# A change to a kernel

A Trainium2 kernel in raw Bass for eight cores. Each change is traced through the code before it is run; then its result is given, and at the end why.

## The inputs

From the reference program:

~~~python
kernel_name = 'mk_adaln_d1_jaxref_r8_c58ec4'
~~~

The reference program's inputs, by name, type and shape, before any split over the cores:

~~~text
L0_attn_x: float32 [8, 512, 128]
L0_attn_wq: float32 [1024, 128]
L0_attn_wk: float32 [1024, 128]
L0_attn_wv: float32 [1024, 128]
L0_attn_wo: float32 [128, 1024]
L0_ffn_g_shared: float32 [128]
L0_ffn_W1_s: float32 [2, 128, 512]
L0_ffn_b1_s: float32 [2, 512]
L0_ffn_W2_s: float32 [2, 512, 128]
L0_ffn_b2_s: float32 [2, 128]
L0_ffn_g_routed: float32 [128]
L0_ffn_W1_r: float32 [8, 128, 512]
L0_ffn_b1_r: float32 [8, 512]
L0_ffn_W2_r: float32 [8, 512, 128]
L0_ffn_b2_r: float32 [8, 128]
L0_ffn_centroids: float32 [128, 8]
L0_c: float32 [8, 128]
L0_wmod: float32 [128, 768]
~~~

## The kernel

This version passes the check below. Parts that the changes do not touch are left out, as marked.

~~~python
from contextlib import ExitStack
import concourse.bass as bass
from concourse import mybir
F32 = mybir.dt.float32
F32R = mybir.dt.float32r
ACT = mybir.ActivationFunctionType
ALU = mybir.AluOpType
AX = mybir.AxisListType
CORES = 8
P = 128
SEQ, C = 512, 128
CHUNKS, DH = 16, 64
PAIRS = CHUNKS // 2
GT = SEQ // CHUNKS
NPOS = GT * CHUNKS
GROUPS = SEQ // GT
QUADS, GQ = SEQ // P, P // GT
IT = NPOS // P
KQ = GQ * IT
TILES = QUADS * KQ
E_S, E_R, HID = 2, 8, 512
E = E_S + E_R
HT = HID // P
TOPK = 2
EPS_LN = 1e-5
EPS_RMS = float(2.0 ** -23)
EULER = 2.718281828459045
RING_S, RING_T, RING_P = 3, 2, 6
RING_H, RING_G, RING_Y, RING_W = 2, 4, 5, 2
EARLY = 7
T_LAG = 5
QK_AT, V_AT, Y_AT = ((1, 3, 8, 11), (0, 3, 8, 11), (0, 3, 8, 11)), ((6, 14), (6, 14), (6, 14)), (12, 14, 15, 15)
QK_OUT, QK_LO, V_OUT = 0, 1, 0
PV_AT = (13, 13, 13, 13, 17, 17, 17, 17)
O_AT = 18
TAIL, LAST_TAIL = 32, 77
LAST_PV, LAST_O, LAST_Y = (69, 73), 74, 77
LAST = 97
HALF_SEQ = SEQ // 2
E_HALVED = 6
HALF_TWO = (0, HALF_SEQ)
UNITS = ([(e, h, t, HALF_SEQ) for t in HALF_TWO for e in range(E_HALVED) for h in range(HT)]
         + [(e, h, 0, SEQ) for e in range(E_HALVED, E - 1) for h in range(HT)]
         + [(E - 1, h, t, HALF_SEQ) for t in HALF_TWO for h in range(HT)])
NU, NA = len(UNITS), E_HALVED * HT
MOD_AT, MOD_STEP, WARM, KEEP_WARM = 2, 2, 6, 1
SPLIT_PLAN = ((9, 33), (34, 38), (39, 43), (44, 45), (46, 48), (49, 51), (52, 53), (54, 56), (68, 73), (82, 83), (84, 88))
SPLIT_SLOTS = [k for first, last in SPLIT_PLAN for k in range(first, last)]
COPY_BEHIND = (1, 2, 5)
FIRST_V_AT, X_AT, Z_AT = (2, 5), 2, 10
GAINS_AT, CENT_AT = (9, 11, 13, 15, 18, 20, 23, 25), 17
A_AT = (66, 67, 69, 72, 74, 76, 76, 77, 77, 77, 78, 78, 78, 79, 79, 79, 82, 82, 82, 82, 85, 85, 87, 88, 89, 90, 91,
        91, 94, 94, 94, 95, 96)
ROUTE_STEP = 13
W2_LAG, END = 4, 9
GATES_AT = 31
SUMS = 1 + E_R
SUM_AT = (34, 48, 51, 52, 53, 56, 63, 64, 69, 71)
FRONT_AT, BACK_AT = (68, 69), 72
ACC_AT = (51, 53, 56, 58, 59)
def end_of(n):
    e = min(n + 1, E - 1)
    return max(u for u in range(NU) if UNITS[u][0] == e and (n != SUMS - 1 or UNITS[u][2] == 0))
def sum_of(e):
    return max(0, e - E_S + 1)
def chain(eng, sem):
    seen = [0]
    def link(ins):
        seen[0] += 1
        ins.then_inc(sem, 1)
        eng.wait_ge(sem, seen[0])
    return link
def program(nc, dram):
    with ExitStack() as ctx:
        sem = lambda name: ctx.enter_context(nc.semaphore(name))
        sb = lambda name, shape, dt=F32: ctx.enter_context(nc.sbuf_tensor("t_" + name, shape, dt))
        psum = lambda name: ctx.enter_context(nc.psum_tensor(name, [P, 512], F32))
        ident, lower = sb("ident", [P, P]), sb("lower", [P, E_R, E_R])
        x, hT, hTq = sb("x", [P, QUADS, C]), sb("hT", [P, QUADS, P]), sb("hTq", [P, QUADS, P])
        mod = sb("mod", [P, 4, C])
        modT = sb("modT", [P, 3])
        unH, unL = sb("unH", [P, SEQ], F32R), sb("unL", [P, SEQ], F32R)
        wq, wk, wv, wo = (sb(name, [P, CHUNKS * DH]) for name in ("wq", "wk", "wv", "wo"))
        raw = sb("raw", [P, RING_W, 2, HID])
        b1, b2T, cent, g2 = sb("b1", [P, E * HT]), sb("b2T", [P, E]), sb("cent", [P, E_R]), sb("g2", [P, 2])
# ... lines 86 to 88 left out
        cT, ec = sb("cT", [P, 1]), sb("ec", [P, 1])
        wmod = raw[:].rearrange("p r k n -> p (r k n)")[:, 0:6 * C]
        stats, mv, rstd = sb("stats", [P, 6]), sb("mv", [P, QUADS, 2]), sb("rstd", [P, QUADS])
        sign, signT = sb("sign", [P, 2, C]), sb("signT", [P, 1])
        Q, KH, KL = (sb(name, [P, 2, GQ, NPOS], F32R) for name in ("Q", "KH", "KL"))
        V = sb("V", [P, 2, GQ, IT, DH])
        prob = sb("prob", [P, RING_P, NPOS])
        PT = sb("PT", [P, GQ, IT, NPOS])
        O = sb("O", [P, PAIRS, P])
        nmax, den, rden = (sb(name, [P, RING_P]) for name in ("nmax", "den", "rden"))
        xq, uq, unq, gu = (sb(name, [P, C]) for name in ("xq", "uq", "unq", "gu"))
        sq, scB = unq, gu
        mv2, rstd2, ms, rr, inv = sb("mv2", [P, 2]), sb("rstd2", [P, 1]), sb("ms", [P, 1]), sb("rr", [P, 1]), sb("inv", [P, 1])
        euler, minus_half = sb("euler", [P, E_R]), sb("minus_half", [P, 1])
        neg_logit, score = sb("neg_logit", [P, QUADS, E_R]), sb("score", [P, QUADS, E_R])
        total, rank, gate = sb("total", [P, 1]), sb("rank", [P, E_R]), sb("gate", [P, QUADS, E_R])
        higher, same = sb("higher", [P, E_R, E_R]), sb("same", [P, E_R, E_R])
        gT = sb("gT", [P, SEQ])
        gates = nc.dram_tensor("gates", (E_R, SEQ), F32, kind="Internal").ap()
        GH, GL = KH[:, 1], KL[:, 1]
        acc = PT[:, 3, 3, :]
        def part(n):
            return PT[:, n // IT, n % IT, :]
        w_late = (Q[:, 0], KH[:, 0], KL[:, 0])
        W_PARTS = ("w1H", "w1L", "w2H", "w2L")
        def weights(name, e):
            return w_early[name][:, e, :] if e < EARLY else w_late[e - EARLY][:, W_PARTS.index(name), :]
        bank_s = [psum("bank_s%d" % i) for i in range(RING_S)]
        bank_t = [psum("bank_t%d" % i) for i in range(RING_T)]
        bank_o, bank_qkv, bank_yu = psum("bank_o"), psum("bank_qkv"), psum("bank_yu")
        VW = IT * DH
        ps_y, ps_u = bank_yu[:, 0:C], bank_yu[:, C:2 * C]
        first_k, first_q = (bank_s[0], bank_s[1], bank_s[2], bank_qkv), (bank_yu, bank_o)
        first_v = (bank_t[1][:, 0:VW], bank_t[1][:, VW:2 * VW], bank_o[:, 0:VW], bank_o[:, VW:2 * VW])
        ps_mod, ps_modT, ps_z = bank_yu, bank_t[1][:, 0:2 * P], (bank_t[0], bank_t[0], bank_o, bank_o)
        bank_h, bank_y = (bank_s[0], bank_s[1]), (bank_t[0], bank_t[1], bank_o, bank_s[2], bank_qkv)
        bank_x, bank_back = bank_yu, (bank_yu, bank_t[0])
        c_loaded, small_loaded = sem("c_loaded"), sem("small_loaded")
        wmod_loaded = [sem("wmod_loaded%d" % i) for i in range(2)]
        x_loaded = [sem("x_loaded%d" % q) for q in range(QUADS)]
        wk_loaded = [sem("wk_loaded%d" % i) for i in range(2)]
        wq_loaded, hq_ready, wv_loaded, wo_loaded = sem("wq_loaded"), sem("hq_ready"), sem("wv_loaded"), sem("wo_loaded")
        expert_loaded = [sem("expert_loaded%d" % i) for i in range(RING_W)]
        const_ready, zero_ready, exp_c, silu_ready, modT_done, modT_ready, mod_done, mod_out, wo_ready = map(sem, (
            "const_ready", "zero_ready", "exp_c", "silu_ready", "modT_done", "modT_ready", "mod_done", "mod_out", "wo_ready"))
        mv_ready, rstd_ready, z_ready, zT_done, h_ready = map(sem, (
            "mv_ready", "rstd_ready", "z_ready", "zT_done", "h_ready"))
        first_k_done, qk_done, part_hi, part_lo, k_copied, v_done, first_v_ready, v_ready = map(sem, (
            "first_k_done", "qk_done", "part_hi", "part_lo", "k_copied", "v_done", "first_v_ready", "v_ready"))
        s_done, max_done, exp_done, rden_done, p_scaled, t_done, t_out, pv_done, o_dve, o_act, y_done = map(sem, (
            "s_done", "max_done", "exp_done", "rden_done", "p_scaled", "t_done", "t_out", "pv_done", "o_dve", "o_act",
            "y_done"))
        x_new, mv2_ready, rstd2_ready, u_ready, ms_ready, rr_ready, un_ready, x_out = map(sem, (
            "x_new", "mv2_ready", "rstd2_ready", "u_ready", "ms_ready", "rr_ready", "un_ready", "x_out"))
        unT_done, un_hi, un_lo, logit_done, logit_out, score_exp, cent_ready = map(sem, (
            "unT_done", "un_hi", "un_lo", "logit_done", "logit_out", "score_exp", "cent_ready"))
        w_split, h_done, g_ready, g_hi, g_lo, w2_done, y_gated, acc_done = map(sem, (
            "w_split", "h_done", "g_ready", "g_hi", "g_lo", "w2_done", "y_gated", "acc_done"))
        gate_ready, gT_done, gT_out, gate_out, back_done, res_ready, stored = map(sem, (
            "gate_ready", "gT_done", "gT_out", "gate_out", "back_done", "res_ready", "stored"))
        gates_stored, gate_loaded = sem("gates_stored"), [sem("gate_loaded%d" % i) for i in range(2)]
        dve_chain, pool_chain = sem("dve_chain"), sem("pool_chain")
        HALF = (slice(0, DH), slice(DH, P))
        def wait(eng, s, count):
            if count > 0:
                eng.wait_ge(s, count)
        def by_group(rows, bank):
            return bank[rows, :].rearrange("p (c g t) -> p c g t", c=4, g=GQ)
        def into_groups(buf, rows, par, half, odd):
            v = buf[rows, par, :, :].rearrange("p g (c o t) -> p o c g t", o=2, t=GT)
            return v[:, odd, 4 * half:4 * half + 4]
        def o_half(m, p, odd):
            slot = (2 * p + m) % GQ
            return (O[HALF[odd], :, slot * GT:(slot + 1) * GT],
                    bank_o[HALF[m], :].rearrange("p (c o t) -> p o c t", o=2, t=GT)[:, odd])
        def qk_bank(quad, f):
            return first_q[f - 2] if quad == 0 else bank_qkv
        def v_bank(quad, slot):
            return first_v[slot] if quad == 0 else bank_qkv[:, slot % 2 * VW:(slot % 2 + 1) * VW]
        def tail_quad(k, offset):
            if k == LAST_TAIL + offset:
                return QUADS - 1
            q, r = divmod(k - TAIL - offset, KQ)
            return q if r == 0 and 0 <= q < QUADS - 1 else None
        def out_pair(k):
            if k == LAST_O:
                return GROUPS // 2 - 1
            p, r = divmod(k - O_AT, 8)
            return p if r == 0 and 0 <= p < GROUPS // 2 - 1 else None
        def units_at(k):
            return [u for u, at in enumerate(A_AT) if at == k]
        def y_bank(s, t0):
            return bank_y[(s + (s == SUMS - 1 and t0 > 0)) % RING_Y]
        def g_buffer(u):
            return prob[:, (TILES + u % RING_G) % RING_P, 0:UNITS[u][3]]
        LATE_UNITS = range(len(A_AT), NU + END)
        def pe_qk(pe, quad, f):
            w, half = (wk, wq)[f // 2], f % 2
            if quad == 0:
                pe.wait_ge(wq_loaded, 16)
            else:
                if quad > 1 or f > 1:
                    pe.wait_ge(v_ready, GQ * (quad - 1) + f - f % 2)
                if f % 2:
                    pe.wait_ge(part_lo, 2 * (4 * quad + f))
            pe.wait_ge(*((h_ready, quad + 1) if f < 2 else (hq_ready, quad + 1)))
            for c in range(4):
                pair = 4 * half + c
                mm = pe.matmul(qk_bank(quad, f)[:, c * P:(c + 1) * P], w[:, pair * P:(pair + 1) * P], (hT, hTq)[f // 2][:, quad, :],
                               start=True, stop=True)
            mm.then_inc(qk_done, 1)
        def pe_first_k(pe, n):
            half, odd = divmod(n, 2)
            if odd == 0:
                pe.wait_ge(wk_loaded[half], 16)
            pe.wait_ge(h_ready, 1)
            for c in range(4):
                chunk = 2 * (4 * half + c) + odd
                for m in range(2):
                    mm = pe.matmul(first_k[n][HALF[m], c * P:(c + 1) * P], wk[:, chunk * DH:(chunk + 1) * DH],
                                   hT[:, 0, :], start=True, stop=True, tile_position=(0, m * DH))
            mm.then_inc(first_k_done, 1)
        def pe_v(pe, quad, slot):
            if quad == 0 and slot == 0:
                pe.wait_ge(wv_loaded, 16)
            if quad == 0 and slot == 2:
                pe.wait_ge(part_lo, 8)
            if quad and slot % 2 == 0:
                pe.wait_ge(part_lo, 2 * (4 * quad + slot) + 4)
            rows = wv[:].rearrange("p (a c d) -> p c a d", c=4, d=DH)
            for c in range(4):
                mm = pe.matmul(v_bank(quad, slot)[c * GT:(c + 1) * GT, :], hT[:, quad, slot * GT:(slot + 1) * GT],
                               rows[:, c], start=True, stop=True, tile_position=(0, c * GT))
            mm.then_inc(v_done, 1)
        def pe_score(pe, k):
            if k < TILES:
                quad, kq = divmod(k, KQ)
                par, slot, i = quad % 2, kq // IT, k % IT
                if k == 0:
                    pe.wait_ge(part_lo, 6)
                if k == 2:
                    pe.wait_ge(part_lo, 8)
                if quad and kq == 0:
                    pe.wait_ge(part_lo, 8 * (quad + 1))
                    pe.wait_ge(k_copied, 64 * quad)
                wait(pe, exp_done, k - RING_S + 1)
                for part in (KH, KL):
                    mm = pe.matmul(bank_s[k % RING_S][:], Q[:, par, slot, i * P:(i + 1) * P], part[:, par, slot, :],
                                   start=(part is KH), stop=(part is KL))
                mm.then_inc(s_done, 1)
        def pe_turn(pe, k):
            kt = k - T_LAG
            if 0 <= kt < TILES:
# ... lines 242 to 247 left out
                for a in range(IT):
                    mm = pe.transpose(bank_t[kt % RING_T][:, a * P:(a + 1) * P],
                                      prob[:, kt % RING_P, a * P:(a + 1) * P], ident[:])
                mm.then_inc(t_done, 1)
        def pe_values(pe, k):
            quad, kq = divmod(k, KQ)
            if quad + 1 < QUADS and kq in V_AT[quad]:
                for slot in range(2):
                    pe_v(pe, quad + 1, 2 * V_AT[quad].index(kq) + slot)
        def pe_products(pe, k):
            for j, at in enumerate(PV_AT):
                p, r = divmod(k - at, 8)
                if r == 0 and 0 <= p < GROUPS // 2 - 1:
                    pe_pv(pe, p, j)
                if k == LAST_PV[j // IT]:
                    pe_pv(pe, GROUPS // 2 - 1, j)
        def pe_project(pe, k):
            quad, kq = divmod(k, KQ)
            if quad + 1 < QUADS and kq in QK_AT[quad]:
                pe_qk(pe, quad + 1, QK_AT[quad].index(kq))
        def pe_out(pe, k):
# ... lines 269 to 301 left out
        def pe_slot(pe, k):
            pe_values(pe, k)
            pe_score(pe, k)
            pe_turn(pe, k)
            pe_out(pe, k)
            pe_project(pe, k)
            pe_products(pe, k)
            pe_tail(pe, k)
            for u in units_at(k):
                pe_unit(pe, u)
        def pe_pv(pe, p, j):
            half, a = divmod(j, IT)
            cols = slice(half * NPOS // 2, (half + 1) * NPOS // 2)
            if a == 0:
                pe.wait_ge(t_out, 8 * p + IT + 2 * (half + 1))
            if j == 0:
                pe.wait_ge(*((v_ready, 2 * p + 2 - GQ) if p > 1 else (first_v_ready, GQ)))
                pe.wait_ge(h_ready, QUADS)
                wait(pe, o_dve, 2 * p)
                wait(pe, o_act, 2 * p)
# ... lines 322 to 327 left out
        def pe_unit(pe, u):
            if u < NU:
# ... lines 330 to 335 left out
                if u == NA:
                    pe.wait_ge(un_lo, QUADS)
                wait(pe, g_ready, u - RING_H + 1)
                for n_pass, (w, un) in enumerate((("w1H", unH), ("w1H", unL), ("w1L", unH))):
# ... lines 340 to 342 left out
                if u == GATES_AT:
                    pe.wait_ge(gate_ready, QUADS)
                    for q in range(QUADS):
                        mm = pe.transpose(bank_x[0:E_R, q * P:(q + 1) * P], gate[:, q, :], ident[:])
# ... lines 347 to 370 left out
        BACK_ROWS = (acc, part(SUMS - 3), part(SUMS - 2), part(SUMS - 1))
        def back_at(q):
            return bank_back[q // 2][:, q % 2 * P:(q % 2 + 1) * P]
        def pe_back(pe, half, rows):
            for n in rows:
                if n == 0:
# ... lines 377 to 382 left out
                if n == 3:
                    pe.wait_ge(y_gated, SUMS + half)
                for q in range(2 * half, 2 * half + 2):
                    mm = pe.matmul(back_at(q), BACK_ROWS[n][:, q * P:(q + 1) * P], ident[:],
                                   start=(n == 0 and q % 2 == 0), stop=(n == 3), is_transpose=True, skip_group_check=True)
                if n == 3:
                    mm.then_inc(back_done, 1)
        def act_qk(act, quad, f):
            for odd in range(2):
                act.wait_ge(qk_done, 4 * quad + f - 1)
                act.activation(into_groups((KH, Q)[f // 2], HALF[0], quad % 2, f % 2, odd),
                               by_group(HALF[odd], qk_bank(quad, f)), ACT.Copy).then_inc(part_hi, 1)
        def act_score(act, k):
            if k < TILES:
                act.wait_ge(max_done, k + 1)
                wait(act, t_done, k - RING_P + 1)
                r = k % RING_P
                act.activation(prob[:, r, :], bank_s[k % RING_S][:], ACT.Exp, bias=nmax[:, r:r + 1],
                               accum_out=den[:, r:r + 1]).then_inc(exp_done, 1)
        def act_project(act, k):
            quad, kq = divmod(k - QK_OUT, KQ)
            if 0 <= quad and quad + 1 < QUADS and kq in QK_AT[quad]:
                act_qk(act, quad + 1, QK_AT[quad].index(kq))
        def act_turn(act, k):
            kt = k - T_LAG
            if 0 <= kt < TILES:
                g, i = divmod(kt, IT)
                act.wait_ge(t_done, kt + 1)
                if i == 0:
                    wait(act, pv_done, g // 2 - 1)
                act.activation(PT[:, g % GQ, :, i * P:(i + 1) * P],
                               bank_t[kt % RING_T][:].rearrange("p (a q) -> p a q", a=IT), ACT.Copy).then_inc(t_out, 1)
        def act_out(act, k):
            p = out_pair(k)
            if p is not None:
                act.wait_ge(pv_done, p + 1)
                wait(act, y_done, p // 2)
                for odd in range(2):
                    o, sums = o_half(1, p, odd)
                    act.activation(o, sums, ACT.Copy).then_inc(o_act, 1)
        def act_first_k(act, n):
            act.wait_ge(first_k_done, n + 1)
            act.activation(into_groups(KH, slice(0, P), 0, *divmod(n, 2)), by_group(slice(0, P), first_k[n]), ACT.Copy
                           ).then_inc(part_hi, 1)
        def act_first_v(act, slot):
            act.wait_ge(v_done, slot - slot % 2 + 2)
            act.activation(V[:, 0, slot, :, :], v_bank(0, slot).rearrange("p (a d) -> p a d", d=DH), ACT.Copy
                           ).then_inc(first_v_ready, 1)
        def act_slot(act, k):
            act_out(act, k)
            act_turn(act, k)
            act_project(act, k)
            act_score(act, k)
            quad = tail_quad(k, 3)
            if quad is not None:
                act.wait_ge(u_ready, quad + 1)
                act.activation(sq[:], uq[:], ACT.Square, accum_out=ms[:]).then_inc(ms_ready, 1)
            quad = tail_quad(k, 7)
            if quad is not None:
                act.wait_ge(unT_done, quad + 1)
                act.activation(unH[:, quad * P:(quad + 1) * P], ps_u, ACT.Copy).then_inc(un_hi, 1)
            if k == TILES + 1:
                act.preload_act_table_set("gelu_and_others")
            for u in units_at(k):
                act_unit(act, u)
        def act_unit(act, u):
            if u < NU:
                n, (e, h) = UNITS[u][3], UNITS[u][:2]
                if u < RING_G:
                    act.wait_ge(t_done, TILES - RING_P + u + 1)
                act.wait_ge(h_done, u + 1)
                wait(act, g_lo, u - RING_G + 1)
                b = e * HT + h
                act.activation(g_buffer(u), bank_h[u % RING_H][:, 0:n], ACT.Gelu, bias=b1[:, b:b + 1]
                               ).then_inc(g_ready, 1)
            v = u - 1
            if 0 <= v < NU:
                n = UNITS[v][3]
                if v == 0:
                    act.wait_ge(s_done, TILES)
                wait(act, w2_done, v - RING_G + 1)
                act.wait_ge(g_ready, v + 1)
                act.activation(GH[:, v % RING_G, 0:n], g_buffer(v), ACT.Copy).then_inc(g_hi, 1)
            if u == GATES_AT + 1:
                act.wait_ge(gT_done, 1)
                act.activation(gT[0:E_R, :], bank_x[0:E_R, :], ACT.Copy).then_inc(gT_out, 1)
        def dve_qk(dve, quad, f, odd):
            dve.wait_ge(part_hi, 2 * (4 * quad + f) + odd + 1)
            hi, lo = ((KH, KL), (Q, Q))[f // 2]
            dve.tensor_tensor(into_groups(lo, HALF[f // 2], quad % 2, f % 2, odd), by_group(HALF[odd], qk_bank(quad, f)),
                              into_groups(hi, HALF[0], quad % 2, f % 2, odd), ALU.subtract).then_inc(part_lo, 1)
        def dve_first_k(dve, n):
            dve.wait_ge(part_hi, n + 1)
            dve.tensor_tensor(into_groups(KL, slice(0, P), 0, *divmod(n, 2)), by_group(slice(0, P), first_k[n]),
                              into_groups(KH, slice(0, P), 0, *divmod(n, 2)), ALU.subtract).then_inc(part_lo, 1)
        def dve_v(dve, quad, slot):
            dve.wait_ge(v_done, GQ * quad + slot - slot % 2 + 2)
            wait(dve, pv_done, 2 * (quad - 2) + slot // 2 + 1)
            dve.tensor_copy(V[:, quad % 2, slot, :, :], v_bank(quad, slot).rearrange("p (a d) -> p a d", d=DH)
                            ).then_inc(v_ready, 1)
        def dve_slot(dve, link, k):
            p = out_pair(k)
            if p is not None:
                dve.wait_ge(pv_done, p + 1)
                wait(dve, y_done, p // 2)
                for odd in range(2):
                    o, sums = o_half(0, p, odd)
                    dve.tensor_copy(o, sums).then_inc(o_dve, 1)
            if k < TILES:
                r = k % RING_P
                dve.wait_ge(s_done, k + 1)
                dve.tensor_reduce(nmax[:, r:r + 1], bank_s[k % RING_S][:], AX.X, ALU.max, negate=True
                                  ).then_inc(max_done, 1)
            quad, kq = divmod(k - V_OUT, KQ)
            if 0 <= quad and quad + 1 < QUADS and kq in V_AT[quad]:
                for slot in range(2):
                    dve_v(dve, quad + 1, 2 * V_AT[quad].index(kq) + slot)
            quad, kq = divmod(k - QK_LO, KQ)
            if 0 <= quad and quad + 1 < QUADS and kq in QK_AT[quad]:
                for odd in range(2):
                    dve_qk(dve, quad + 1, QK_AT[quad].index(kq), odd)
            if 1 <= k <= TILES:
                r = (k - 1) % RING_P
# ... lines 506 to 510 left out
        def dve_mod(dve, link, step):
            g, gc = mod[:, 0:4:3, :], modT[:, 2:3]
            if step == 0:
                dve.wait_ge(mod_out, 2)
                dve.tensor_scalar(sign[:], g, 0.0, 2.0, ALU.is_ge, ALU.mult)
                link(dve.tensor_scalar(signT[:], gc, 0.0, 2.0, ALU.is_ge, ALU.mult))
# ... lines 517 to 525 left out
            if step == 5:
                link(dve.tensor_scalar(mod[:, 2, :], mod[:, 2, :], 1.0, None, ALU.add))
            if step in (6, 7):
                if step == 6:
                    dve.wait_ge(wo_loaded, 16)
                w = wo[:].rearrange("p (a c) -> p a c", c=C)[:, (step - 6) * PAIRS // 2:(step - 5) * PAIRS // 2]
                dve.tensor_tensor(w, w, mod[:, 0, :].unsqueeze(1).to_broadcast([P, PAIRS // 2, C]), ALU.mult
                                  ).then_inc(wo_ready, 1)
        def dve_tail(dve, link, k):
# ... lines 535 to 543 left out
            if quad is not None:
                dve.wait_ge(rstd2_ready, quad + 1)
                link(dve.tensor_scalar(uq[:], xq[:], mv2[:, 0:1], rstd2[:], ALU.subtract, ALU.mult))
                link(dve.tensor_tensor(uq[:], uq[:], mod[:, 2, :], ALU.mult))
                dve.tensor_tensor(uq[:], uq[:], mod[:, 1, :], ALU.add).then_inc(u_ready, 1)
            quad = tail_quad(k, 5)
            if quad is not None:
# ... lines 551 to 554 left out
            if quad is not None:
                cols = slice(quad * P, (quad + 1) * P)
                dve.wait_ge(un_hi, quad + 1)
                dve.tensor_tensor(unL[:, cols], ps_u, unH[:, cols], ALU.subtract).then_inc(un_lo, 1)
            quad = tail_quad(k, 10)
            if quad is not None:
# ... lines 561 to 588 left out
        def dve_unit(dve, u):
# ... lines 590 to 600 left out
            if u in SUM_AT:
# ... lines 602 to 613 left out
                ins.then_inc(y_gated, 1)
        def dve_back(dve, half):
            quads = slice(2 * half, 2 * half + 2)
            dve.wait_ge(back_done, half + 1)
            dve.tensor_tensor(x[:, quads, :], bank_back[half][:, 0:HALF_SEQ].rearrange("p (q c) -> p q c", c=C),
                              x[:, quads, :], ALU.add).then_inc(res_ready, 1)
        def split_step(pool, i):
            e, step = divmod(i, 5)
            w1, w2 = raw[:, e % RING_W, 0, :], raw[:, e % RING_W, 1, :]
            if e == EARLY and step == 0:
                pool.wait_ge(s_done, (QUADS - 1) * KQ)
            if step == 0:
                pool.wait_ge(expert_loaded[e % RING_W], 32 * (e // RING_W + 1))
# ... lines 627 to 630 left out
            if step == 2:
                pool.tensor_tensor(weights("w1L", e), w1, weights("w1H", e), ALU.subtract).then_inc(w_split, 1)
            if step == 3:
                split_link(pool.tensor_scalar(weights("w2H", e), w2, 1.0, 0.0, ALU.mult, ALU.add))
            if step == 4:
                pool.tensor_tensor(weights("w2L", e), w2, weights("w2H", e), ALU.subtract).then_inc(w_split, 1)
        pool_links = []
        def split_link(ins):
            pool_links[0](ins)
        def pool_slot(pool, k):
# ... lines 641 to 652 left out
            if quad is not None:
                pool.wait_ge(ms_ready, quad + 1)
                pool_links[0](pool.tensor_scalar(rr[:], ms[:], C * EPS_RMS, 1.0, ALU.add, ALU.mult))
                pool.tensor_tensor(rr[:], rr[:], minus_half[:], ALU.pow).then_inc(rr_ready, 1)
                pool_links[0](pool.tensor_tensor(gu[:], uq[:], mod[:, 3, :], ALU.mult))
                pool.tensor_tensor(x[:, quad, :], xq[:], gu[:], ALU.add).then_inc(x_out, 1)
            quad = tail_quad(k, 11)
# ... lines 660 to 664 left out
        def load_expert(eng, e):
            w1, w2, i = ("w1s", "w2s", e) if e < E_S else ("w1r", "w2r", e - E_S)
            done = expert_loaded[e % RING_W]
            eng.dma_start(raw[:, e % RING_W, 0, :], dram[w1][i]).then_inc(done, 16)
            eng.dma_start(raw[:, e % RING_W, 1, :].rearrange("p (h c) -> p h c", h=HT),
                          dram[w2][i].rearrange("(h p) c -> p h c", p=P)).then_inc(done, 16)
        def copy_keys(sp, quad):
            for half in range(2):
                for buf, ready in ((KH, part_hi), (KL, part_lo)):
                    sp.wait_ge(ready, 2 * (4 * quad + half) + 2)
                    cols = slice(8 * half * GT, 8 * (half + 1) * GT)
                    sp.dma_start(buf[HALF[1], quad % 2, :, cols].bitcast(F32),
                                 buf[HALF[0], quad % 2, :, cols].bitcast(F32)).then_inc(k_copied, 16)
        block = ctx.enter_context(nc.Block())
        @block.sync
        def _(sp):
            xr = dram["x"].rearrange("(q p) c -> p q c", p=P)
            sp.dma_start(x[:, 0, :], xr[:, 0, :]).then_inc(x_loaded[0], 16)
            sp.dma_start(wmod[:, 0:2 * C], dram["wmod"][:, 0:2 * C]).then_inc(wmod_loaded[0], 16)
            for i in range(2):
                cols = slice(i * 4 * P, (i + 1) * 4 * P)
                sp.dma_start(wk[:, cols], dram["wkT"][:, cols]).then_inc(wk_loaded[i], 16)
            sp.dma_start(wq[:], dram["wqT"]).then_inc(wq_loaded, 16)
            for q in range(1, QUADS):
                sp.dma_start(x[:, q, :], xr[:, q, :]).then_inc(x_loaded[q], 16)
            sp.dma_start(wv[:], dram["wvT"]).then_inc(wv_loaded, 16)
            sp.dma_start(wmod[:, 2 * C:], dram["wmod"][:, 2 * C:]).then_inc(wmod_loaded[1], 16)
            for name, t in (("cent", cent), ("g2", g2), ("b1", b1), ("b2T", b2T)):
                sp.dma_start(t[:], dram[name]).then_inc(small_loaded, 16)
            sp.dma_start(wo[:], dram["woT"]).then_inc(wo_loaded, 16)
            sp.wait_ge(mod_done, 2)
            for e in range(E):
                if e >= RING_W:
                    sp.wait_ge(w_split, 2 * (e - RING_W + 1))
                load_expert(sp, e)
                if e in COPY_BEHIND:
                    copy_keys(sp, COPY_BEHIND.index(e) + 1)
            sp.wait_ge(gT_out, 1)
            sp.dma_start(gates, gT[0:E_R, :]).then_inc(gates_stored, 16)
            sp.wait_ge(gates_stored, 16)
            for s in range(1, SUMS):
                sp.dma_start(part(s), gates[s - 1, :].partition_broadcast(P)).then_inc(gate_loaded[(s - 1) // 4], 16)
            out = dram["out"].rearrange("(q p) c -> p q c", p=P)
            for i in range(2):
                half = slice(i * QUADS // 2, (i + 1) * QUADS // 2)
                sp.wait_ge(res_ready, i + 1)
                sp.dma_start(out[:, half, :], x[:, half, :]).then_inc(stored, 16)
            sp.wait_ge(stored, 32)
        @block.tensor
        def _(pe):
            pe.wait_ge(zero_ready, 1)
            for i in range(WARM):
                pe.matmul(bank_s[0][:, 0:P], uq[:], uq[:], start=True, stop=True)
            pe.wait_ge(silu_ready, 1)
            pe.wait_ge(wmod_loaded[0], 16)
            for k in range(2):
                mm = pe.matmul(ps_modT[:, k * P:(k + 1) * P], wmod[:, k * C:(k + 1) * C], scB[:], start=True, stop=True)
            mm.then_inc(modT_done, 1)
            pe.wait_ge(const_ready, 1)
            pe.wait_ge(z_ready, 1)
            pe.transpose(ps_z[0][:, 0:P], hT[:, 0, :], ident[:]).then_inc(zT_done, 1)
            for i in range(KEEP_WARM):
                pe.matmul(bank_s[0][:, 0:P], uq[:], uq[:], start=True, stop=True)
            for n in range(4):
                pe_first_k(pe, n)
            for f in range(2, 4):
                pe_qk(pe, 0, f)
            pe.wait_ge(z_ready, 2)
            pe.transpose(ps_z[1][:, P:2 * P], hT[:, 1, :], ident[:]).then_inc(zT_done, 1)
            for k in range(LAST):
                pe_slot(pe, k)
                if k == Z_AT:
                    pe.wait_ge(z_ready, QUADS)
                    pe.wait_ge(first_v_ready, GQ)
                    for q in range(2, QUADS):
                        mm = pe.transpose(ps_z[q][:, q * P:(q + 1) * P], hT[:, q, :], ident[:])
                    mm.then_inc(zT_done, 1)
                if k in FIRST_V_AT:
                    for slot in range(2):
                        pe_v(pe, 0, 2 * FIRST_V_AT.index(k) + slot)
                if k == MOD_AT:
                    pe.wait_ge(wmod_loaded[1], 16)
                    pe.matmul(ps_mod[:], scB[:], wmod[:, 2 * C:6 * C], start=True, stop=True).then_inc(mod_done, 1)
                if k == MOD_AT + MOD_STEP:
                    pe.wait_ge(mod_out, 1)
                    pe.matmul(ps_mod[:, 0:1], wmod[:, 5 * C:6 * C], scB[:, 0:1], start=True, stop=True).then_inc(mod_done, 1)
            for u in LATE_UNITS:
                for half in range(2):
                    if u == FRONT_AT[half]:
                        pe.wait_ge(gT_out, 1)
                        pe_back(pe, half, (0, 1))
                if u == BACK_AT:
                    pe_back(pe, 0, (2, 3))
                pe_unit(pe, u)
            pe_back(pe, 1, (2, 3))
        @block.scalar
        def _(act):
            act.preload_act_table_set("exp_and_others")
            act.dma_start(cT[:], dram["cT"]).then_inc(c_loaded, 16)
            act.wait_ge(c_loaded, 16)
            act.activation(ec[:], cT[:], ACT.Exp, scale=-1.0).then_inc(exp_c, 1)
            act.wait_ge(modT_ready, 1)
            def modulated(q):
                act.wait_ge(zT_done, min(q, 2) + 1)
                act.activation(hT[:, q, :], ps_z[q][:, q * P:(q + 1) * P], ACT.Identity, scale=modT[:, 1:2],
                               bias=modT[:, 0:1]).then_inc(h_ready, 1)
            modulated(0)
            for n in range(4):
                act_first_k(act, n)
            for f in range(2, 4):
                act_qk(act, 0, f)
            modulated(1)
            for k in range(LAST):
                act_slot(act, k)
                if k in FIRST_V_AT:
                    for slot in range(2):
                        act_first_v(act, 2 * FIRST_V_AT.index(k) + slot)
                if k == Z_AT:
                    for q in range(2, QUADS):
                        modulated(q)
                if k == MOD_AT:
                    act.wait_ge(mod_done, 1)
                    act.activation(mod[:].rearrange("p k c -> p (k c)"), ps_mod[:], ACT.Copy).then_inc(mod_out, 1)
                if k == MOD_AT + MOD_STEP:
                    act.wait_ge(mod_done, 2)
                    act.activation(modT[:, 2:3], ps_mod[:, 0:1], ACT.Copy).then_inc(mod_out, 1)
            for u in LATE_UNITS:
                act_unit(act, u)
        @block.vector
        def _(dve):
            link = chain(dve, dve_chain)
            def statistics(q):
                dve.wait_ge(x_loaded[q], 16)
                wait(dve, mv_ready, q)
                link(dve.bn_stats(stats[:], x[:, q, :]))
                dve.bn_aggr(mv[:, q, :], stats[:]).then_inc(mv_ready, 1)
            dve.memset(uq[:], 0.0).then_inc(zero_ready, 1)
            statistics(0)
            dve.wait_ge(exp_c, 1)
            link(dve.tensor_scalar(ec[:], ec[:], 1.0, None, ALU.add))
            link(dve.reciprocal(ec[:], ec[:]))
            dve.tensor_tensor(scB[:], ec[:].to_broadcast([P, P]), cT[:].to_broadcast([P, P]), ALU.mult
                              ).then_inc(silu_ready, 1)
            dve.wait_ge(rstd_ready, 1)
            dve.tensor_scalar(hT[:, 0, :], x[:, 0, :], mv[:, 0, 0:1], rstd[:, 0:1], ALU.subtract, ALU.mult
                              ).then_inc(z_ready, 1)
            dve.wait_ge(modT_done, 1)
            dve.tensor_copy(modT[:, 0:1], ps_modT[:, 0:1])
            dve.tensor_scalar(modT[:, 1:2], ps_modT[:, P:P + 1], 1.0, None, ALU.add).then_inc(modT_ready, 1)
            dve_first_k(dve, 0)
            dve_first_k(dve, 1)
# ... lines 816 to 818 left out
            for f in range(2, 4):
                for odd in range(2):
                    dve_qk(dve, 0, f, odd)
            for k in range(LAST):
                dve_slot(dve, link, k)
                if k == X_AT:
                    for q in range(2, QUADS):
                        statistics(q)
                if k in GAINS_AT:
                    dve_mod(dve, link, GAINS_AT.index(k))
                if k == CENT_AT:
                    dve.wait_ge(small_loaded, 64)
                    link(dve.tensor_copy(centH[:], cent[:]))
                    dve.tensor_tensor(centL[:], cent[:], centH[:], ALU.subtract).then_inc(cent_ready, 1)
                    dve.tensor_tensor(b2s[:], b2T[:, 0:1], b2T[:, 1:2], ALU.add)
            for u in LATE_UNITS:
# ... lines 835 to 839 left out
        def _(pool):
# ... lines 841 to 846 left out
            def scaled(q):
                pool.wait_ge(h_ready, q + 1)
                pool.tensor_scalar(hTq[:, q, :], hT[:, q, :], float(DH) ** -0.5, 1.0, ALU.mult, ALU.mult
                                   ).then_inc(hq_ready, 1)
            def deviation(q):
                pool.wait_ge(mv_ready, q + 1)
                link(pool.tensor_scalar(rstd[:, q:q + 1], mv[:, q, 1:2], EPS_LN, 1.0, ALU.add, ALU.mult))
                return pool.tensor_tensor(rstd[:, q:q + 1], rstd[:, q:q + 1], minus_half[:], ALU.pow)
            def normalized(q):
                link(deviation(q))
                pool.tensor_scalar(hT[:, q, :], x[:, q, :], mv[:, q, 0:1], rstd[:, q:q + 1], ALU.subtract, ALU.mult
                                   ).then_inc(z_ready, 1)
# ... lines 859 to 874 left out
            for s in range(1, SUMS):
                if s % 4 == 1:
                    pool.wait_ge(gate_loaded[s // 4], 64)
                pool.tensor_scalar(part(s), part(s), modT[:, 2:3], 1.0, ALU.mult, ALU.mult).then_inc(gate_out, 1)
def kernel(L0_attn_x, L0_attn_wq, L0_attn_wk, L0_attn_wv, L0_attn_wo, L0_ffn_g_shared, L0_ffn_W1_s, L0_ffn_b1_s,
           L0_ffn_W2_s, L0_ffn_b2_s, L0_ffn_g_routed, L0_ffn_W1_r, L0_ffn_b1_r, L0_ffn_W2_r, L0_ffn_b2_r,
# ... lines 881 to 899 left out
    dram = {k[:-5]: nc.dram_tensor(k, v.shape, F32, kind="ExternalInput").ap() for k, v in maps[0].items()}
    dram["out"] = nc.dram_tensor("out_dram", (SEQ, C), F32, kind="ExternalOutput").ap()
# ... lines 902 to 905 left out
~~~

## The check

Each version is built for the chip and then run in the instruction-level simulator with its race detector on. The run must end, and the outputs must be finite and agree with the reference within bounds. A version can fail by a data race, a semaphore race, a deadlock, NaN or inf, wrong values, a read of memory that it has not written, or a refusal by the build. The simulator fills memory that was never written with NaN and refuses most reads of bytes that still belong to an earlier tile.

## Change 1, to the kernel above

~~~diff
--- before.py
+++ after.py
@@ -43,7 +43,7 @@
          + [(e, h, 0, SEQ) for e in range(E_HALVED, E - 1) for h in range(HT)]
          + [(E - 1, h, t, HALF_SEQ) for t in HALF_TWO for h in range(HT)])
 NU, NA = len(UNITS), E_HALVED * HT
-MOD_AT, MOD_STEP, WARM, KEEP_WARM = 2, 2, 6, 1
+WARM, KEEP_WARM = 8, 2
 SPLIT_PLAN = ((9, 33), (34, 38), (39, 43), (44, 45), (46, 48), (49, 51), (52, 53), (54, 56), (68, 73), (82, 83), (84, 88))
 SPLIT_SLOTS = [k for first, last in SPLIT_PLAN for k in range(first, last)]
 COPY_BEHIND = (1, 2, 5)
@@ -120,13 +120,13 @@
         ps_y, ps_u = bank_yu[:, 0:C], bank_yu[:, C:2 * C]
         first_k, first_q = (bank_s[0], bank_s[1], bank_s[2], bank_qkv), (bank_yu, bank_o)
         first_v = (bank_t[1][:, 0:VW], bank_t[1][:, VW:2 * VW], bank_o[:, 0:VW], bank_o[:, VW:2 * VW])
-        ps_mod, ps_modT, ps_z = bank_yu, bank_t[1][:, 0:2 * P], (bank_t[0], bank_t[0], bank_o, bank_o)
+        ps_mod, ps_gate, ps_modT, ps_z = bank_t[1], bank_t[0][:, 2 * P:2 * P + 1], bank_t[1][:, 0:2 * P], (bank_t[0], bank_t[0], bank_o, bank_o)
         bank_h, bank_y = (bank_s[0], bank_s[1]), (bank_t[0], bank_t[1], bank_o, bank_s[2], bank_qkv)
         bank_x, bank_back = bank_yu, (bank_yu, bank_t[0])
         c_loaded, small_loaded = sem("c_loaded"), sem("small_loaded")
         wmod_loaded = [sem("wmod_loaded%d" % i) for i in range(2)]
         x_loaded = [sem("x_loaded%d" % q) for q in range(QUADS)]
-        wk_loaded = [sem("wk_loaded%d" % i) for i in range(2)]
+        wk_loaded = [sem("wk_loaded%d" % i) for i in range(4)]
         wq_loaded, hq_ready, wv_loaded, wo_loaded = sem("wq_loaded"), sem("hq_ready"), sem("wv_loaded"), sem("wo_loaded")
         expert_loaded = [sem("expert_loaded%d" % i) for i in range(RING_W)]
         const_ready, zero_ready, exp_c, silu_ready, modT_done, modT_ready, mod_done, mod_out, wo_ready = map(sem, (
@@ -157,6 +157,8 @@
         def into_groups(buf, rows, par, half, odd):
             v = buf[rows, par, :, :].rearrange("p g (c o t) -> p o c g t", o=2, t=GT)
             return v[:, odd, 4 * half:4 * half + 4]
+        def first_key(buf, n):
+            return buf[:, 0, :, :].rearrange("p g (c t) -> p c g t", t=GT)[:, 4 * n:4 * n + 4]
         def o_half(m, p, odd):
             slot = (2 * p + m) % GQ
             return (O[HALF[odd], :, slot * GT:(slot + 1) * GT],
@@ -198,12 +200,10 @@
                                start=True, stop=True)
             mm.then_inc(qk_done, 1)
         def pe_first_k(pe, n):
-            half, odd = divmod(n, 2)
-            if odd == 0:
-                pe.wait_ge(wk_loaded[half], 16)
+            pe.wait_ge(wk_loaded[n], 16)
             pe.wait_ge(h_ready, 1)
             for c in range(4):
-                chunk = 2 * (4 * half + c) + odd
+                chunk = 4 * n + c
                 for m in range(2):
                     mm = pe.matmul(first_k[n][HALF[m], c * P:(c + 1) * P], wk[:, chunk * DH:(chunk + 1) * DH],
                                    hT[:, 0, :], start=True, stop=True, tile_position=(0, m * DH))
@@ -211,6 +211,7 @@
         def pe_v(pe, quad, slot):
             if quad == 0 and slot == 0:
                 pe.wait_ge(wv_loaded, 16)
+                pe.wait_ge(mod_out, 1)
             if quad == 0 and slot == 2:
                 pe.wait_ge(part_lo, 8)
             if quad and slot % 2 == 0:
@@ -422,7 +423,7 @@
                     act.activation(o, sums, ACT.Copy).then_inc(o_act, 1)
         def act_first_k(act, n):
             act.wait_ge(first_k_done, n + 1)
-            act.activation(into_groups(KH, slice(0, P), 0, *divmod(n, 2)), by_group(slice(0, P), first_k[n]), ACT.Copy
+            act.activation(first_key(KH, n), by_group(slice(0, P), first_k[n]), ACT.Copy
                            ).then_inc(part_hi, 1)
         def act_first_v(act, slot):
             act.wait_ge(v_done, slot - slot % 2 + 2)
@@ -473,8 +474,8 @@
                               into_groups(hi, HALF[0], quad % 2, f % 2, odd), ALU.subtract).then_inc(part_lo, 1)
         def dve_first_k(dve, n):
             dve.wait_ge(part_hi, n + 1)
-            dve.tensor_tensor(into_groups(KL, slice(0, P), 0, *divmod(n, 2)), by_group(slice(0, P), first_k[n]),
-                              into_groups(KH, slice(0, P), 0, *divmod(n, 2)), ALU.subtract).then_inc(part_lo, 1)
+            dve.tensor_tensor(first_key(KL, n), by_group(slice(0, P), first_k[n]),
+                              first_key(KH, n), ALU.subtract).then_inc(part_lo, 1)
         def dve_v(dve, quad, slot):
             dve.wait_ge(v_done, GQ * quad + slot - slot % 2 + 2)
             wait(dve, pv_done, 2 * (quad - 2) + slot // 2 + 1)
@@ -681,14 +682,15 @@
             xr = dram["x"].rearrange("(q p) c -> p q c", p=P)
             sp.dma_start(x[:, 0, :], xr[:, 0, :]).then_inc(x_loaded[0], 16)
             sp.dma_start(wmod[:, 0:2 * C], dram["wmod"][:, 0:2 * C]).then_inc(wmod_loaded[0], 16)
-            for i in range(2):
-                cols = slice(i * 4 * P, (i + 1) * 4 * P)
+            for i in range(4):
+                cols = slice(i * 2 * P, (i + 1) * 2 * P)
                 sp.dma_start(wk[:, cols], dram["wkT"][:, cols]).then_inc(wk_loaded[i], 16)
             sp.dma_start(wq[:], dram["wqT"]).then_inc(wq_loaded, 16)
-            for q in range(1, QUADS):
+            sp.dma_start(x[:, 1, :], xr[:, 1, :]).then_inc(x_loaded[1], 16)
+            sp.dma_start(wmod[:, 2 * C:], dram["wmod"][:, 2 * C:]).then_inc(wmod_loaded[1], 16)
+            sp.dma_start(wv[:], dram["wvT"]).then_inc(wv_loaded, 16)
+            for q in range(2, QUADS):
                 sp.dma_start(x[:, q, :], xr[:, q, :]).then_inc(x_loaded[q], 16)
-            sp.dma_start(wv[:], dram["wvT"]).then_inc(wv_loaded, 16)
-            sp.dma_start(wmod[:, 2 * C:], dram["wmod"][:, 2 * C:]).then_inc(wmod_loaded[1], 16)
             for name, t in (("cent", cent), ("g2", g2), ("b1", b1), ("b2T", b2T)):
                 sp.dma_start(t[:], dram[name]).then_inc(small_loaded, 16)
             sp.dma_start(wo[:], dram["woT"]).then_inc(wo_loaded, 16)
@@ -729,6 +731,10 @@
                 pe_first_k(pe, n)
             for f in range(2, 4):
                 pe_qk(pe, 0, f)
+            pe.wait_ge(wmod_loaded[1], 16)
+            pe.wait_ge(modT_ready, 1)
+            pe.matmul(ps_mod[:], scB[:], wmod[:, 2 * C:6 * C], start=True, stop=True).then_inc(mod_done, 1)
+            pe.matmul(ps_gate, wmod[:, 5 * C:6 * C], scB[:, 0:1], start=True, stop=True).then_inc(mod_done, 1)
             pe.wait_ge(z_ready, 2)
             pe.transpose(ps_z[1][:, P:2 * P], hT[:, 1, :], ident[:]).then_inc(zT_done, 1)
             for k in range(LAST):
@@ -742,12 +748,6 @@
                 if k in FIRST_V_AT:
                     for slot in range(2):
                         pe_v(pe, 0, 2 * FIRST_V_AT.index(k) + slot)
-                if k == MOD_AT:
-                    pe.wait_ge(wmod_loaded[1], 16)
-                    pe.matmul(ps_mod[:], scB[:], wmod[:, 2 * C:6 * C], start=True, stop=True).then_inc(mod_done, 1)
-                if k == MOD_AT + MOD_STEP:
-                    pe.wait_ge(mod_out, 1)
-                    pe.matmul(ps_mod[:, 0:1], wmod[:, 5 * C:6 * C], scB[:, 0:1], start=True, stop=True).then_inc(mod_done, 1)
             for u in LATE_UNITS:
                 for half in range(2):
                     if u == FRONT_AT[half]:
@@ -773,7 +773,11 @@
                 act_first_k(act, n)
             for f in range(2, 4):
                 act_qk(act, 0, f)
+            act.wait_ge(mod_done, 1)
+            act.activation(mod[:].rearrange("p k c -> p (k c)"), ps_mod[:], ACT.Copy).then_inc(mod_out, 1)
             modulated(1)
+            act.wait_ge(mod_done, 2)
+            act.activation(modT[:, 2:3], ps_gate, ACT.Copy).then_inc(mod_out, 1)
             for k in range(LAST):
                 act_slot(act, k)
                 if k in FIRST_V_AT:
@@ -782,12 +786,6 @@
                 if k == Z_AT:
                     for q in range(2, QUADS):
                         modulated(q)
-                if k == MOD_AT:
-                    act.wait_ge(mod_done, 1)
-                    act.activation(mod[:].rearrange("p k c -> p (k c)"), ps_mod[:], ACT.Copy).then_inc(mod_out, 1)
-                if k == MOD_AT + MOD_STEP:
-                    act.wait_ge(mod_done, 2)
-                    act.activation(modT[:, 2:3], ps_mod[:, 0:1], ACT.Copy).then_inc(mod_out, 1)
             for u in LATE_UNITS:
                 act_unit(act, u)
         @block.vector
~~~

### Trace

1. The hunks in order.
 - Constants: `MOD_AT, MOD_STEP` go; `WARM` 6→8, `KEEP_WARM` 1→2.
 - Banks: `ps_mod` moves from `bank_yu` to all of `bank_t[1]`; new `ps_gate` is column 256 of `bank_t[0]`.
 - `wk_loaded` grows from 2 to 4 semaphores.
 - New view `first_key`.
 - `pe_first_k`: chunks 4n..4n+3, wait on `wk_loaded[n]`.
 - `pe_v(0,0)`: new wait on `mod_out` 1.
 - `act_first_k`, `dve_first_k` write and read through `first_key`.
 - SP: `wk` in four loads; x1, late `wmod`, `wv`, x2, x3 reordered.
 - PE: both modulation matmuls now sit before the transpose of quad 1, and leave slots 2 and 4.
 - ACT: the two evacuations now sit around `modulated(1)`, and leave slots 2 and 4.

2. Warm-up. `pe.matmul(bank_s[0][:, 0:P], uq[:], uq[:], ...)` runs 8 times after `zero_ready`, then twice before `pe_first_k(0)`, which writes `bank_s[0]` on the same PE queue. The Trainium skill says that matmuls start and complete in program order. No other engine reads `bank_s[0]` before `first_k_done` 1. Nothing arises here.

3. Weight pieces. Piece i loads columns 256i..256i+255; 4·256 = 1024 = CHUNKS·DH. `pe_first_k(n)` reads chunk 4n+c at columns (4n+c)·64. For n=0 that is 0..255, for n=2 512..767, for n=3 768..1023, each exactly the awaited piece. `pe_qk(quad>=1, f<2)` reads any `wk` pair, and by then PE has waited on all four pieces. Each piece has its own semaphore and a single wait of 16.

4. Semaphore budget. Two, two, four, four, four, two for the loads (18), then 9+5+8 (40), 11+8 (59), 7+8+7 (81), gates 3, chains 2: about 86, far below 256.

5. Do the key columns land where they landed before? The old form sent block c of bank n to chunk 2·(4·half+c)+odd with the view `(c o t)`. The new view `(c t)` has c=16, t=32; `[:, 4n:4n+4]` has shape [128, 4, 4, 32]. `by_group` on 512 columns gives [128, 4, 4, 32] with c stepping 128 columns. Bank n, block c holds chunk 4n+c and lands in positions 32·(4n+c) of each group g. For n=1, c=2: chunk 6, columns 192..223. The four calls cover chunks 0..15 once. Order inside NPOS matches the old chunk·32+t. KL uses the same view for output and subtrahend, so high and low agree. All operands start at partition 0, with one PSUM input. Values unchanged.

6. Who depends on the old coverage order? `pe_score` at k=0 waits `part_lo` 6. The printed increments are four for `first_k`, then two for f=2, so 6 means all K plus half 0 of Q; tiles i=0,1 use Q positions 0..255. At k=2 it waits 8. Two of the `dve_first_k` calls fall in unprinted lines 816 to 818, but their count is not touched. `dve_qk(0,2,0)` waits `part_hi` 5, which is four first keys plus one. Consistent.

7. `ps_mod` in `bank_t[1]`. Could PE overwrite `ps_modT` while DVE still reads it? DVE reads it in `tensor_copy(modT[:, 0:1], ...)` and then in the `tensor_scalar` that increments `modT_ready`. PE does `pe.wait_ge(modT_ready, 1)` before the matmul. DVE is strict FIFO, so that increment also covers the copy. The modT write is needed earlier anyway by `modulated(0)`. Closed.

8. Next writer of `bank_t[1]`: `pe_v(0,0)` at k=2, with output in `bank_t[1][:, 0:VW]`. The ACT copy of `mod` reads the whole bank. The added `pe.wait_ge(mod_out, 1)` is met only by that copy, since the gate copy comes later on the ACT queue. Slot 1 follows in PE order. Scores k=0..2 use `bank_s`, and `pe_project` at k=1 uses `bank_qkv`. `pe_turn` reaches `bank_t[1]` at kt=1, k=6. Closed.

9. `ps_gate` in `bank_t[0]`. At its write, ACT's read of `ps_z[0]` is over: `pe_first_k` waited `h_ready` 1. Next PE transposes quad 1 into columns 128..255 of the same bank. Could ACT be reading `ps_gate` meanwhile? ACT's order is mod copy, `modulated(1)` with `act.wait_ge(zT_done, 2)`, then the gate copy. The gate read therefore starts after the transpose has completed. The transpose clears written bits in the bank, not data, so column 256 keeps its value, and neither group accumulates afterwards.

10. Next writer of `bank_t[0]`: `pe_turn` with kt=0 at k=5. Lines 242 to 247 are unseen. The printed `pe_score(3)` does `wait(pe, exp_done, 1)`; that increment belongs to ACT's slot-0 exp, queued behind both `modulated(1)` and the gate copy. ACT is strict FIFO, so both reads of the bank are finished before k=5.

11. Operands of the moved matmuls. `wmod` columns 256..767 are awaited by `wmod_loaded[1]`; the gate's stationary slice 640..767 lies inside. `scB` was written before `silu_ready`, awaited earlier. Output is [128, 512], one bank, and [128, 1]. `scB` aliases `gu`, whose printed later writer is Pool in the tail. `wmod` aliases `raw`; SP still waits `mod_done` 2 before any expert load, and the second increment belongs to the last reader of `wmod`.

12. Deadlock at the head? PE needs `wmod_loaded[1]`, issued by SP with no wait before it. ACT needs `mod_done` 1, which PE gives after `pe_qk(0,3)`; that needs `wq_loaded` and `hq_ready` 1 (Pool, from `h_ready` 1) and nothing from ACT beyond `modulated(0)`. PE then needs `z_ready` 2, whose chain of statistics and normalisation rests on x1 and not on `mod`. ACT's `zT_done` 2 and `mod_done` 2 both come before PE's slot 0. PE's `mod_out` 1 at k=2 was given before ACT's slot 0. No cycle in the printed lines.

13. Removed blocks. The waits that go are `wmod_loaded[1]` at k=2 and `mod_out` 1 at k=4 on PE, and two `mod_done` waits on ACT; all return at the head or in `pe_v`. `bank_yu` loses its modulation use; its earlier user `first_q[0]` is read out by `part_lo` 6, which k=0 awaits, and tails begin at k=32. `dve_mod` at k=9 still waits `mod_out` 2, covering `mod` and column 2 of `modT`. ACT's write of that column is disjoint from columns 0:2 that `modulated` reads.

14. Earlier expert loads. SP may now reach `copy_keys(1)` sooner, but it waits on `part_hi` 10 and `part_lo` 10. For quad 2 the destination has the parity of quad 0. PE issues `pe_qk(2,0)` at slot 16 or later, after quad 0's scores, so `part_hi` 18 implies those scores are done, whatever the timing. Expert reload waits on `w_split` are unchanged.

15. DMA order. x2 and x3 arrive after `wv`, each with its own semaphore; DVE's `statistics(2)` waits its own. `small_loaded` 64 still requires all four small loads.

16. Remaining uncertainty: a left-out line could still name `MOD_AT`, or depend on `bank_yu` holding modulation. No printed line does. The riskiest new access is ACT's read of `ps_gate` in a bank shared with the quad-1 transpose and later turns; it is closed by ACT's `zT_done` wait on one side and PE's `exp_done` 1 wait at k=3 on the other. The forecast is that the version passes.

Verdict before the run: it passes the check (chance of passing: 88 in 100).

### Result

The version passed the check.

## Why change 1 passed

A near version failed with a data race:

~~~text
PsumBankConflict: PSUM bank conflict (core 0): Activation READ(bank_t0) and the earlier PE WRITE(bank_t0) both use PSUM bank 3, partitions 0-31, and nothing orders them: the earlier instruction is PE instruction #56 and engine Activation is only synchronized with PE instructions through #55.
Prior Instruction I-215 :  PE Matmult wait:S[z_ready]>=2 out=[dt.float32@bank_t0_set+128:[[512, 128], [1, 128]]] in=[dt.float32@t_ident_set:[[128, 128], [1, 128]], dt.float32@t_hT_set+128:[[512, 128], [1, 128]]] start_tensor_calc=True stop_tensor_calc=True is_transpose=True tile_size=(128, 128) tile_position=(0, 0)  update:S[zT_done]++1
[cut]
~~~

From that version to this one:

~~~diff
--- before.py
+++ after.py
@@ -776,7 +776,7 @@
             act.wait_ge(mod_done, 1)
             act.activation(mod[:].rearrange("p k c -> p (k c)"), ps_mod[:], ACT.Copy).then_inc(mod_out, 1)
+            modulated(1)
             act.wait_ge(mod_done, 2)
             act.activation(modT[:, 2:3], ps_gate, ACT.Copy).then_inc(mod_out, 1)
-            modulated(1)
             for k in range(LAST):
                 act_slot(act, k)
~~~

The risky spot is `bank_t[0]`. `ps_gate` is column 256 of that bank, and right after the gate matmul PE transposes quad 1 into columns 128 to 255 of it. The two share no bytes, but both are in one bank, and the message shows that the detector orders accesses by bank and partition.

PE's order is the mod matmul, the gate matmul, `pe.wait_ge(z_ready, 2)`, then the transpose with `zT_done`. ACT's gate copy waits for `mod_done` 2, which says nothing about the transpose. In this version `modulated(1)` stands before that copy, and its `act.wait_ge(zT_done, min(q, 2) + 1)` waits for 2. The copy therefore starts after the transpose is complete.

The near version has `modulated(1)` after the copy. Its message names an ACT read of `bank_t0` against the transpose at `bank_t0_set+128` that updates `zT_done`, with ACT synchronized only through PE #55. Counting PE's printed matmuls and transposes from 1 (8 warm-up, 2 for modT, 1 transpose, 2 keep-warm, 32 in `pe_first_k`, 8 in `pe_qk`, then the mod matmul) makes #55 the gate matmul and #56 the quad-1 transpose. The Trainium skill's page on PSUM states the same rule: two engines in one bank and quadrant collide, even at disjoint columns.

The bank's next writer, `pe_turn` at k=5, comes after `wait(pe, exp_done, k - RING_S + 1)` asked for 1 at k=3, and that exp is queued behind the gate copy. In `bank_t[1]`, `modT_ready` and `mod_out` 1 do the same work.

The trace in hindsight. The forecast was right. Step 9 decided it: it asked whether ACT could be reading `ps_gate` during the transpose and closed this with the `zT_done` 2 wait in `modulated(1)`. The near version's race confirms that this order is what matters. Step 6 leaned on the left-out `dve_first_k` calls, and step 12 on partly left-out code for `z_ready` 2. The pass settles, for the simulator, the doubt in step 16 about an unseen use of `MOD_AT` or of modulation in `bank_yu`. The chip was not run.

To carry over. When a small PSUM result is moved into a bank that another PE write uses soon after, check that its reader is ordered against that next write to the bank, and not only after its own producer, even if the columns are disjoint.
